# Cross attention: a separate buffer for the transposed probability blocks of odd score groups, with the matching waits moved

A Trainium2 kernel in raw Bass, reviewed for correctness before it was run.

## The reference

~~~python
import numpy as np
import jax
import jax.numpy as jnp
def _softmax(x, axis=-1):
    return jax.nn.softmax(x, axis=axis)
def _gelu(x):
    return jax.nn.gelu(x, approximate=True)
def _silu(x):
    return jax.nn.silu(x)
def _sigmoid(x):
    return jax.nn.sigmoid(x)
def _layernorm(x, axis=-1, eps=1e-05):
    m = jnp.mean(x, axis=axis, keepdims=True)
    v = jnp.var(x, axis=axis, keepdims=True)
    return (x - m) / jnp.sqrt(v + eps)
def _scatter_add(tgt, idx, src, axis=0):
    return tgt.at[idx].add(src)
def _segment_sum(src, seg, n):
    return jax.ops.segment_sum(src, seg, n)
kernel_name = 'mk_perceiver_d1_seqx_r2_2d3ca2'
def setup_inputs(seed: int=0):
    np.random.seed(seed)
    _w = jnp.asarray
    def _rec_inputs():
        import jax
        import jax.numpy as jnp
        _rk = jax.random.key(seed)
        x = -0.0002928 + 1 * jax.random.normal(jax.random.fold_in(_rk, 1), (64, 64, 512), jnp.float32)
        _lenS = 64 - jax.random.randint(jax.random.fold_in(_rk, 7), (64,), 0, max(1, 64 // 4) + 1, jnp.int32)
        _lenS2 = 512 - jax.random.randint(jax.random.fold_in(_rk, 8), (64,), 0, max(1, 512 // 4) + 1, jnp.int32)
        _ctx_1024P = jax.random.normal(jax.random.fold_in(_rk, 11), (64, 16, 512), jnp.float32)
        _ctx_1024c = jax.random.dirichlet(jax.random.fold_in(_rk, 511), 0.3 * jnp.ones((16,), jnp.float32), (64, 512))
        _ctx_1024t = jnp.einsum('bsk,bkd->bsd', _ctx_1024c, _ctx_1024P)
        _ctx_1024t = _ctx_1024t * jax.lax.rsqrt(jnp.mean(jnp.square(_ctx_1024t)) + 1e-12) * 0.953939
        ctx_1024 = -1.39393e-06 + 0.999914 * (_ctx_1024t + 0.3 * jax.random.normal(jax.random.fold_in(_rk, 611), (64, 512, 512), jnp.float32))
        _validS = jnp.arange(64)[None, :] < _lenS[:, None]
        _validS2 = jnp.arange(512)[None, :] < _lenS2[:, None]
        _causal = jnp.tril(jnp.ones((64, 64), dtype=bool))
        mask_1x1xSxS2_bk1 = jnp.broadcast_to(_validS2[0:1, None, None, :], (1, 1, 64, 512))
        return (x, ctx_1024, mask_1x1xSxS2_bk1)
    x, ctx_1024, mask_1x1xSxS2_bk1 = _rec_inputs()
    def _L0_xattn_setup():
        import jax, jax.numpy as jnp
        import numpy as np
        HEADS = 16
        D_MODEL = 512
        D_K = D_MODEL // HEADS
        B, S = (2, 1024)
        key = jax.random.key(seed)
        k = jax.random.split(key, 7)
        Q = jax.random.normal(k[0], (B, S, D_MODEL), dtype=jnp.float32)
        K = jax.random.normal(k[1], (B, S, D_MODEL), dtype=jnp.float32)
        V = jax.random.normal(k[2], (B, S, D_MODEL), dtype=jnp.float32)
        mask = jnp.triu(jnp.ones((S, S), dtype=bool), k=1)[None, None, :, :]
        scale = 1.0 / np.sqrt(D_MODEL)
        W_Q = jax.random.normal(k[3], (D_MODEL, D_MODEL), dtype=jnp.float32) * scale
        W_K = jax.random.normal(k[4], (D_MODEL, D_MODEL), dtype=jnp.float32) * scale
        W_V = jax.random.normal(k[5], (D_MODEL, D_MODEL), dtype=jnp.float32) * scale
        W_O = jax.random.normal(k[6], (D_MODEL, D_MODEL), dtype=jnp.float32) * scale
        return {'Q': Q, 'K': K, 'V': V, 'mask': mask, 'W_Q': W_Q, 'W_K': W_K, 'W_V': W_V, 'W_O': W_O}
    _L0_xattn_all = _L0_xattn_setup()
    _L0_xattn_in = {k: v for k, v in _L0_xattn_all.items() if k in ('W_Q', 'W_K', 'W_V', 'W_O')}
    del _L0_xattn_all
    def _L0_attn_setup():
        import jax, jax.numpy as jnp
        import numpy as np
        EMBED_DIM = 512
        NUM_HEADS = 16
        TOP_K = 64
        key = jax.random.key(seed)
        ks = jax.random.split(key, 9)
        B, S, E = (2, 1024, EMBED_DIM)
        sc = 1.0 / np.sqrt(E)
        inp = {'x': jax.random.normal(ks[0], (B, S, E), dtype=jnp.float32)}
        names = ['Wq', 'bq', 'Wk', 'bk', 'Wv', 'bv', 'Wo', 'bo']
        for i, n in enumerate(names):
            if n.startswith('W'):
                inp[n] = jax.random.normal(ks[i + 1], (E, E), dtype=jnp.float32) * sc
            else:
                inp[n] = jnp.zeros((E,), dtype=jnp.float32)
        return inp
    _L0_attn_all = _L0_attn_setup()
    _L0_attn_in = {k: v for k, v in _L0_attn_all.items() if k in ('Wq', 'bq', 'Wk', 'bk', 'Wv', 'bv', 'Wo', 'bo')}
    del _L0_attn_all
    def _L0_ffn_setup():
        import jax, jax.numpy as jnp
        import numpy as np
        EPS = 1e-05
        def _quantize(W):
            gamma = jnp.mean(jnp.abs(W))
            return jnp.clip(jnp.round(W / (gamma + EPS)), -1.0, 1.0)
        key = jax.random.key(seed)
        k_x, k_w1, k_b1, k_w2, k_b2 = jax.random.split(key, 5)
        n_embd = 512
        d_ff = 4 * n_embd
        B, S = (4, 2048)
        bound1 = 1.0 / np.sqrt(n_embd)
        bound2 = 1.0 / np.sqrt(d_ff)
        x = jax.random.normal(k_x, (B, S, n_embd), dtype=jnp.float32)
        W1 = jax.random.uniform(k_w1, (d_ff, n_embd), jnp.float32, -bound1, bound1)
        b1 = jax.random.uniform(k_b1, (d_ff,), jnp.float32, -bound1, bound1)
        W2 = jax.random.uniform(k_w2, (n_embd, d_ff), jnp.float32, -bound2, bound2)
        b2 = jax.random.uniform(k_b2, (n_embd,), jnp.float32, -bound2, bound2)
        return {'x': x, 'W1': W1, 'b1': b1, 'W2': W2, 'b2': b2}
    _L0_ffn_all = _L0_ffn_setup()
    _L0_ffn_in = {k: v for k, v in _L0_ffn_all.items() if k in ('W1', 'b1', 'W2', 'b2')}
    del _L0_ffn_all
    return {'x': x, 'ctx_1024': ctx_1024, 'mask_1x1xSxS2_bk1': mask_1x1xSxS2_bk1, 'L0_xattn_W_Q': _L0_xattn_in['W_Q'], 'L0_xattn_W_K': _L0_xattn_in['W_K'], 'L0_xattn_W_V': _L0_xattn_in['W_V'], 'L0_xattn_W_O': _L0_xattn_in['W_O'], 'L0_attn_Wq': _L0_attn_in['Wq'], 'L0_attn_bq': _L0_attn_in['bq'], 'L0_attn_Wk': _L0_attn_in['Wk'], 'L0_attn_bk': _L0_attn_in['bk'], 'L0_attn_Wv': _L0_attn_in['Wv'], 'L0_attn_bv': _L0_attn_in['bv'], 'L0_attn_Wo': _L0_attn_in['Wo'], 'L0_attn_bo': _L0_attn_in['bo'], 'L0_ffn_W1': _L0_ffn_in['W1'], 'L0_ffn_b1': _L0_ffn_in['b1'], 'L0_ffn_W2': _L0_ffn_in['W2'], 'L0_ffn_b2': _L0_ffn_in['b2']}
def reference(x, ctx_1024, mask_1x1xSxS2_bk1, L0_xattn_W_Q, L0_xattn_W_K, L0_xattn_W_V, L0_xattn_W_O, L0_attn_Wq, L0_attn_bq, L0_attn_Wk, L0_attn_bk, L0_attn_Wv, L0_attn_bv, L0_attn_Wo, L0_attn_bo, L0_ffn_W1, L0_ffn_b1, L0_ffn_W2, L0_ffn_b2):
    import jax
    import jax.numpy as jnp
    def _L0_xattn_ref(Q, K, V, mask, W_Q, W_K, W_V, W_O):
        import jax, jax.numpy as jnp
        import numpy as np
        HEADS = 16
        D_MODEL = 512
        D_K = D_MODEL // HEADS
        B, S = (2, 1024)
        q = Q @ W_Q.T
        k = K @ W_K.T
        v = V @ W_V.T
        def split(x):
            b, s, _ = x.shape
            return x.reshape(b, s, HEADS, D_K).transpose(0, 2, 1, 3)
        q, k, v = (split(q), split(k), split(v))
        e = jnp.einsum('bhqd,bhkd->bhqk', q, k) / jnp.sqrt(jnp.float32(D_K))
        e = jnp.where(mask, -jnp.inf, e)
        w = jax.nn.softmax(e, axis=-1)
        a = jnp.einsum('bhqk,bhkd->bhqd', w, v)
        b = a.shape[0]
        heads = a.transpose(0, 2, 1, 3).reshape(b, -1, D_MODEL)
        return heads @ W_O.T
    def _L0_attn_ref(x, Wq, bq, Wk, bk, Wv, bv, Wo, bo):
        import jax, jax.numpy as jnp
        import numpy as np
        EMBED_DIM = 512
        NUM_HEADS = 16
        TOP_K = 64
        B, S, E = x.shape
        H = NUM_HEADS
        D = E // H
        k = min(TOP_K, S)
        def proj(W, b):
            return (x @ W.T + b).reshape(B, S, H, D).transpose(0, 2, 1, 3)
        Q, K, V = (proj(Wq, bq), proj(Wk, bk), proj(Wv, bv))
        scores = jnp.einsum('bhqd,bhkd->bhqk', Q, K) / jnp.sqrt(jnp.float32(D))
        _, topi = jax.lax.top_k(scores, k)
        bb = jnp.arange(B)[:, None, None, None]
        hh = jnp.arange(H)[None, :, None, None]
        qq = jnp.arange(S)[None, None, :, None]
        sparse_mask = jnp.zeros_like(scores).at[bb, hh, qq, topi].set(1.0)
        attn = jax.nn.softmax(scores * sparse_mask, axis=-1)
        out = jnp.einsum('bhqk,bhkd->bhqd', attn, V)
        out = out.transpose(0, 2, 1, 3).reshape(B, S, E)
        return out @ Wo.T + bo
    def _L0_ffn_ref(x, W1, b1, W2, b2):
        import jax, jax.numpy as jnp
        import numpy as np
        EPS = 1e-05
        def _quantize(W):
            gamma = jnp.mean(jnp.abs(W))
            return jnp.clip(jnp.round(W / (gamma + EPS)), -1.0, 1.0)
        Wq1 = _quantize(W1)
        Wq2 = _quantize(W2)
        h = jax.nn.relu(jnp.einsum('bsd,fd->bsf', x, Wq1) + b1)
        out = jnp.einsum('bsf,df->bsd', h, Wq2) + b2
        return out
    x = x + _L0_xattn_ref(_layernorm(x, axis=-1), ctx_1024, ctx_1024, mask_1x1xSxS2_bk1, L0_xattn_W_Q, L0_xattn_W_K, L0_xattn_W_V, L0_xattn_W_O)
    x = x + _L0_attn_ref(_layernorm(x, axis=-1), L0_attn_Wq, L0_attn_bq, L0_attn_Wk, L0_attn_bk, L0_attn_Wv, L0_attn_bv, L0_attn_Wo, L0_attn_bo)
    x = x + _L0_ffn_ref(_layernorm(x, axis=-1), L0_ffn_W1, L0_ffn_b1, L0_ffn_W2, L0_ffn_b2)
    return x
_drawn_inputs = setup_inputs
def setup_inputs(seed=0):
    import zlib
    import numpy as np
    out = dict(_drawn_inputs(seed))
    spreads = {'L0_attn_bq': (0.0, 0.753),
     'L0_attn_bk': (0.0, 2.0),
     'L0_attn_bv': (0.0, 0.1),
     'L0_attn_bo': (0.0, 0.1)}
    factors = {'L0_ffn_b1': 44.529, 'L0_ffn_b2': 64.0}
    for name, (base, spread) in spreads.items():
        noise = np.random.default_rng([zlib.crc32(name.encode()), seed]).standard_normal(out[name].shape)
        drawn = base * np.exp(spread * noise) if base else spread * noise
        out[name] = jnp.asarray(drawn.astype(out[name].dtype))
    for name, factor in factors.items():
        out[name] = (out[name] * factor).astype(out[name].dtype)
    return out
~~~

## The kernel before

This version passed the check below.

Parts that the change does not touch are left out, as marked.

~~~python
from collections import namedtuple
from contextlib import ExitStack
import concourse.bass as bass
import concourse.mybir as mybir
F32 = mybir.dt.float32
F32R = mybir.dt.float32r
I32 = mybir.dt.int32
U8 = mybir.dt.uint8
ALU = mybir.AluOpType
ACT = mybir.ActivationFunctionType
AXIS = mybir.AxisListType
P = 128
BATCHES, SEQ, D, KEYS = 64, 64, 512, 512
HEADS = 16
DK = D // HEADS
DC = D // P
PAIRS = HEADS // 2
TOKENS = BATCHES * SEQ
FF = 4 * D
FC = FF // P
KEY_TILES = KEYS // P
SCORE_SCALE = float(DK) ** -0.5
MASKED = -1e30
LN_EPS = 1e-5
QUANT_EPS = 1e-5
# ... lines 26 to 48 left out
            return self.prologue.index(name)
        fewer = self.per - len(self.uses["last_but_one"]) if kind == "last" else 0
        n = self.uses[kind].index(name) if name else 0
        return self.first + self.per * u.off - fewer + n
    def at(self, u, name, kind="full"):
        j = self.before(u, name, kind)
        bank, earlier = j % self.banks, j // self.banks
        return bank, earlier if u is None else u.half * (2 * self.per // self.banks) + earlier
def run_steps(eng, units, step):
    step(Unit(0, 0), "full")
    step(Unit(0, 1), "full")
    with eng.Fori(1, units // 2 - 1) as half:
        step(Unit(half, 0), "full")
        step(Unit(half, 1), "full")
    step(Unit(units // 2 - 1, 0), "last_but_one")
    step(Unit(units // 2 - 1, 1), "last")
def build(nc, x, x_t, ctx, mask, w_cross, w_self, bq, bk, bv, bo, w1, b1, w2, b2,
          out):
    x1 = nc.dram_tensor("x1", (TOKENS, D), F32, kind="Internal").ap()
    x2 = nc.dram_tensor("x2", (TOKENS, D), F32, kind="Internal").ap()
    outer = ExitStack()
    with outer:
        def sem(name):
            return outer.enter_context(nc.semaphore(name))
        def sems(name):
            return [sem(f"{name}_{i}") for i in range(2)]
        def sb(stack, name, shape, dt=F32):
            return stack.enter_context(nc.sbuf_tensor(name, shape, dt))
        PJ_01 = [outer.enter_context(nc.psum_tensor(f"project_{i}", [P, 512], F32))[:]
                 for i in range(2)]
        S = outer.enter_context(nc.psum_tensor("scores", [P, 1024], F32))
        PT = outer.enter_context(nc.psum_tensor("project_23", [P, 1024], F32))
        PJ = PJ_01 + [PT[:, 0:512], PT[:, 512:1024]]
        PV = outer.enter_context(nc.psum_tensor("attended_t", [P, 2, 512], F32))
        LAST_O = CROSS_LAST_O = PV[:, 0, :]
        YB = [S[:, 0:512], S[:, 512:1024], PT[:, 0:512], PT[:, 512:1024]]
        ident = sb(outer, "ident", [P, P])
        ones = sb(outer, "ones", [P, P])
        minus_half = sb(outer, "minus_half", [P, 1])
        ln_eps = sb(outer, "ln_eps", [P, 1])
        flag_i = sb(outer, "only_last_tile", [1, 2], I32)
        stats = sb(outer, "ln_stats_buf", [P, 4, 6])
        stats_seen = sb(outer, "stats_seen", [1, 1])
        mean_var = sb(outer, "mean_var", [P, 4, 2])
        var_eps = sb(outer, "var_eps", [P, 4, 1])
        rstd = sb(outer, "rstd", [P, 4, 1])
        abs_sum = sb(outer, "abs_sum", [P, 2, FC])
        abs_total = sb(outer, "abs_total", [P, 2])
        thresh = sb(outer, "thresholds", [P, 2, 2])
        row_max = sb(outer, "row_max", [P, HEADS])
        exp_bias = sb(outer, "exp_bias", [P, 2, HEADS])
        row_sum = sb(outer, "row_sum", [P, HEADS])
        c_row_max = sb(outer, "cross_row_max", [P, 2, PAIRS])
        c_row_sum = sb(outer, "cross_row_sum", [P, 2, PAIRS])
        c_row_scale = sb(outer, "cross_row_scale", [P, 2, PAIRS])
        logit_scale = sb(outer, "logit_scale", [P, 2, 4])
        dk_col = sb(outer, "dk_column", [P, 1])
        row_scale = sb(outer, "row_scale", [P, HEADS])
        bq_sb = sb(outer, "bq_sb", [P, DC])
        bk_sb = sb(outer, "bk_sb", [P, DC])
        b1_sb = sb(outer, "b1_sb", [P, FC])
        with ExitStack() as st:
            ctx_raw_0 = sb(st, "ctx_raw_0", [P, 4, DC, P])
            ck_0 = sb(st, "cross_k_t_0", [P, DC, 4, P])
            cxt_raw = sb(st, "cross_xt_raw", [P, 4, DC, SEQ])
            cxt_hi = sb(st, "cross_xt_hi", [P, 4, DC, SEQ], F32R)
            cxt_lo = sb(st, "cross_xt_lo", [P, 4, DC, SEQ], F32R)
            cx_0 = sb(st, "cross_x_0", [P, 2, D])
            cq_t = sb(st, "cross_q_t", [P, DC, 4, SEQ])
            c_p2 = sb(st, "cross_probs_2", [P, 1024])
            ck_1 = sb(st, "cross_k_t_1", [P, DC, 4, P])
            cx_1 = sb(st, "cross_x_1", [P, 2, D])
            ck_t, cx = [ck_0, ck_1], [cx_0, cx_1]
            c_sp = sb(st, "cross_scores_probs", [P, 2048])
            c_p = [c_sp[:, 1024:2048], c_p2[:]]
            c_pt_0 = sb(st, "cross_probs_t_0", [P, 1024])
            cw_hi = sb(st, "cross_w_hi", [P, 4, DC, D], F32R)
            cw_lo = sb(st, "cross_w_lo", [P, 4, DC, D], F32R)
            ctx_raw_1 = sb(st, "ctx_raw_1", [P, 4, DC, P])
            ctx_raw = [ctx_raw_0, ctx_raw_1]
            ctx_hi = sb(st, "ctx_hi", [P, 2, 4, DC, P], F32R)
            ctx_lo = sb(st, "ctx_lo", [P, 2, 4, DC, P], F32R)
            cv = sb(st, "cross_v", [P, 2, 4, D])
            cat_hi = sb(st, "cross_at_hi", [P, DC, P], F32R)
            cat_lo = sb(st, "cross_at_lo", [P, DC, P], F32R)
            mask_bias = sb(st, "mask_bias", [P, KEYS])
            counts = sb(st, "mask_counts", [P, 4])
            c_s2 = sb(st, "cross_scores_2", [P, 1024])
            c_s = [c_sp[:, 0:1024], c_s2[:]]
            mask_u8 = sb(st, "mask_u8", [P, KEYS], U8)
            c_pt_1 = sb(st, "cross_probs_t_1", [P, 1024])
            c_pt = [c_pt_0, c_pt_1]
            mask_f = c_pt_0[:, 0:KEYS]
        with ExitStack() as st:
            w_raw = sb(st, "ff_w_raw", [P, 2, FC, 512])
        f_weights = ExitStack()
        outer.enter_context(f_weights)
        w1_q = sb(f_weights, "w1_ternary", [P, DC, FF], F32R)
        w2_q = sb(f_weights, "w2_ternary", [P, FC, D], F32R)
        with ExitStack() as st:
            sw_hi = sb(st, "self_w_hi", [P, 4, DC, D], F32R)
            with ExitStack() as raw:
                sw_raw = sb(raw, "self_w_raw", [P, 4, DC, D])
            sw_lo = sb(st, "self_w_lo", [P, 4, DC, D], F32R)
            sxn = sb(st, "self_x_norm", [P, 2, D])
            s_ln_t = sb(st, "self_blocks_t", [P, 2 * D])
            sxt_hi = sb(st, "self_xt_hi", [P, DC, 8, 32], F32R)
            sxt_lo = sb(st, "self_xt_lo", [P, DC, 8, 32], F32R)
            sv = sb(st, "self_v", [P, 2, 2, D])
            sx = sb(st, "self_x", [P, 2, 2, D])
            sk_t = sb(st, "self_k_t", [P, 2, DC, 4, SEQ])
            s_p = sb(st, "self_probs", [P, 1024])
            s_d = sb(st, "self_scores_shifted", [P, 1024])
            s_pt = sb(st, "self_probs_t", [P, 1024])
            f_scratch = sb(st, "ff_weight_scratch", [P, 512])
            sb(st, "self_gap_1", [P, D])
            sat_hi = sb(st, "self_at_hi", [P, DC, P], F32R)
            sat_lo = sb(st, "self_at_lo", [P, DC, P], F32R)
            sb(st, "self_gap_2", [P, 2692])
            bo_sb = sb(st, "bo_sb", [P, D])
            sb(st, "self_gap_3", [P, 512])
            sq_t = sb(st, "self_q_t", [P, 2, DC, 4, SEQ])
            sres = sb(st, "self_residual", [P, 2, 2, D])
            bv_sb = sb(st, "bv_sb", [P, D])
        with ExitStack() as st:
            fx = sb(st, "ff_x", [P, 2, 4, D])
            fxt_1 = sb(st, "ff_xt_1", [P, 2, DC, 2, 8, 32], F32R)
            fxt_0 = sb(st, "ff_xt_0", [P, 2, DC, 2, 8, 32], F32R)
            fres = sb(st, "ff_residual", [P, 2, 4, D])
            fxn_0 = sb(st, "ff_x_norm_0", [P, 2, D])
            f_ln_t = sb(st, "ff_blocks_t", [P, 2 * D])
            h_lo_b = sb(st, "hidden_lo_b", [P, 2, 512], F32R)
            sb(st, "ff_gap_0", [P, 3072])
            h_hi_a = sb(st, "hidden_hi_a", [P, 2, 512], F32R)
            h_raw = sb(st, "hidden", [P, 2, 512])
            h_lo_a = sb(st, "hidden_lo_a", [P, 2, 512], F32R)
            h_hi_b = sb(st, "hidden_hi_b", [P, 2, 512], F32R)
            sb(st, "ff_gap_1", [P, 5120])
            b2_sb = sb(st, "b2_sb", [P, D])
            sb(st, "ff_gap_2", [P, 8])
            fxn_1 = sb(st, "ff_x_norm_1", [P, 2, D])
            fxn = [fxn_0, fxn_1]
            h_hi = [t[:, i, :] for t in (h_hi_a, h_hi_b) for i in range(2)]
            h_lo = [t[:, i, :] for t in (h_lo_a, h_lo_b) for i in range(2)]
            fxt_hi = [t[:, 0] for t in (fxt_0, fxt_1)]
            fxt_lo = [t[:, 1] for t in (fxt_0, fxt_1)]
        const_ready = sem("const_ready")
        mask_in = sem("mask_in")
        mask_step = sem("mask_step")
        mask_counted = sem("mask_counted")
        flag_ready = sem("flag_ready")
        w_in = [sem(f"w_in_{n}") for n in range(4)]
        w_hi_ready = sem("w_hi_ready")
        w_lo_ready = sem("w_lo_ready")
        wq_sum = sem("wq_sum")
        wq_centred = sem("wq_centred")
        class Phase:
            def __init__(self, name):
                s = lambda n: sem(f"{name}_{n}")
                self.x_in = [s(f"x_in_{i}") for i in range(2)]
                self.stats = s("stats")
                self.agg = s("agg")
                self.eps = s("eps")
                self.rstd = s("rstd")
                self.xn = s("xn")
                self.res = s("residual")
                self.pj_full = [s(f"pj_full_{i}") for i in range(4)]
                self.pj_free = [s(f"pj_free_{i}") for i in range(4)]
                self.xt_hi = s("xt_hi")
                self.xt_lo = s("xt_lo")
                self.ln_t = s("ln_t")
                self.ln_in = s("ln_in")
                self.at_hi = s("at_hi")
                self.s_full = s("s_full")
                self.s_free = s("s_free")
                self.s_max = s("s_max")
                self.s_bias = s("s_bias")
                self.s_shifted = s("s_shifted")
                self.p_ready = s("p_ready")
                self.p_sum = s("p_sum")
                self.p_scale = s("p_scale")
                self.p_norm = s("p_norm")
                self.pt_full = s("pt_full")
                self.pt_ready = s("pt_ready")
                self.p_t = s("p_t")
                self.pt_in = [s(f"pt_in_{i}") for i in range(2)]
                self.pv_done = s("pv_done")
                self.at_lo = s("at_lo")
                self.stored = [s(f"stored_{i}") for i in range(2)]
        C = Phase("cross")
# ... lines 239 to 243 left out
        G = Phase("self")
# ... lines 245 to 280 left out
        W_ORDER = (1, 2, 0, 3)
        c_stages = [cv[:, 0].rearrange("p j d -> p (j d)"), cv[:, 1].rearrange("p j d -> p (j d)"),
                    ck_1[:].rearrange("p c j k -> p (c j k)"), c_sp[:]]
        WQ_SUMS = S[:, 512:1024]
        flat_w = lambda t, n: t[:, n].rearrange("p c d -> p (c d)")
# ... lines 286 to 342 left out
        S_UNITS, NT = TOKENS // (4 * SEQ), 2
# ... lines 344 to 371 left out
        S_FIRST, S_SECOND = Unit(0, 0), Unit(0, 1)
        SLOT = [(pair % 2) * 4 + pair // 2 for pair in range(PAIRS)]
# ... lines 374 to 391 left out
            return split_products(e, PJ[bank][:], [
                (tokens_of(sxt_hi, c, t * P, P), tokens_of(sxt_lo, c, t * P, P), sw_hi[:, 2, c, :], sw_lo[:, 2, c, :])
                for c in range(DC)], before_last)
        def self_maxima(e, u, t):
            rows = lambda a: a[:].rearrange("p (g k) -> p g k", g=HEADS)
            wait(e, G.s_full, total(u, NT, t + 1))
            wait(e, G.p_ready, total(u, NT, t))
            nc.vector.reduce_max(row_max[:], rows(S), AXIS.X).then_inc(G.s_max, 1)
            wait(e, G.s_max, total(u, NT, t + 1))
            nc.vector.tensor_tensor(rows(s_d), rows(S),
                                    row_max[:].unsqueeze(2).to_broadcast([P, HEADS, SEQ]),
                                    ALU.subtract).then_inc(G.s_shifted, 1)
        def self_score_products(half, t):
            for c in range(DC):
                for b in range(2):
                    for r in range(4):
                        rows, at = slice(DK * r, DK * r + DK), SEQ * (r % 2)
                        col = SLOT[2 * c + r // 2] * P + b * SEQ
                        last = nc.tensor.matmul(S[at:at + SEQ, col:col + SEQ],
                                                sq_t[rows, half, c, 2 * t + b, :],
                                                sk_t[rows, half, c, 2 * t + b, :],
                                                start=True, stop=True)
            return last
        def self_x_hi(e, v):
            wait(e, G.ln_in, total(v, 64, 64))
            nc.scalar.activation(sxt_hi[:], sx_chunks, ACT.Copy).then_inc(G.xt_hi, 1)
        def self_x_lo(e, v):
            wait(e, G.xt_hi, total(v, 1, 1))
            nc.vector.tensor_tensor(sxt_lo[:], sx_chunks, sxt_hi[:].bitcast(F32), ALU.subtract) \
                .then_inc(G.xt_lo, 1)
        def self_qk_copy(bank, half, name):
            n = int(name[1])
            dst, bias = (sq_t, bq_sb) if name[0] == "Q" else (sk_t, bk_sb)
            for i in range(2):
                last = nc.scalar.activation(
                    dst[:, half, 2 * n + i, :, :].rearrange("p b s -> p (b s)"),
                    PJ[bank][:, 256 * i:256 * i + 256], ACT.Identity,
                    bias=bias[:, 2 * n + i:2 * n + i + 1])
            return last
        def self_k1_copy(bank, half):
            for i in range(2):
                last = nc.vector.tensor_scalar(
                    sk_t[:, half, 2 + i, :, :].rearrange("p b s -> p (b s)"),
                    PJ[bank][:, 256 * i:256 * i + 256], bk_sb[:, 2 + i:3 + i], None, ALU.add)
            return last
        def self_v_copy(bank, half, t):
            return nc.vector.tensor_tensor(sv[:, half, t, :], PJ[bank][:], bv_sb[:], ALU.add)
        CROSS_FILLER, PE_FILLER = 0, 0
        class Cross:
            def __init__(self, kt):
                self.kt, self.b = kt, 4 // kt
                self.units = BATCHES // self.b
                self.tokens = self.b * SEQ
                self.nt = max(1, self.b // 2)
                self.tp = min(P, self.tokens)
                two = self.nt == 2
                full = (["K0", "K1", "K2", "K3", "V0", "V1", "V2"]
                        + ["O0"] * two + ["Q0", "Q1", "V3", f"O{self.nt - 1}"])
                self.banks = Banks(
                    [f"K{i}" for i in range(4)] + [f"V{i}" for i in range(4)] + ["Q0", "Q1"],
                    full, full,
                    ["k0", "k1", "q0", "q1", "v0", "v1"] + ["O0"] * two, 4 if two else 2)
                self.batch = (lambda q: q) if kt == 1 else (lambda q: 0)
                self.slot = ((lambda pair: (pair % 2) * 4 + pair // 2) if kt == 1 else
                             (lambda pair: pair % 2))
                self.x = x.rearrange("(u t p) d -> u t p d", t=self.nt, p=self.tp)
                self.x1 = x1.rearrange("(u t p) d -> u t p d", t=self.nt, p=self.tp)
                self.x_t = x_t.rearrange("(u b) p n -> u b p n", b=self.b)
                self.ctx = (ctx.rearrange("(u b) k p n -> u b k p n", b=self.b)[:, :, 3]
                            if kt == 1 else ctx)
                self.attended_t = lambda t: PV[:, t, 0:DC * self.tp].rearrange("p (c s) -> p c s", c=DC)
                self.tile_of = (lambda q: q // 2) if two else (lambda q: 0)
        def cross_sync(e, K):
            def load_ctx(v):
                wait(e, ctx_lo_ready, total(v, 1, -1))
                for j in range(4):
                    e.dma_start(ctx_raw[parity(v)][:, j, :, :].rearrange("p c k -> p (c k)"),
                                K.ctx[number(v), j]).then_inc(ctx_in[parity(v)], 16)
            def load_x(v):
                for t in range(K.nt):
                    e.dma_start(cx[parity(v)][0:K.tp, t, :], K.x[number(v), t]) \
                        .then_inc(C.x_in[parity(v)], 16)
            def load_xt(v):
                wait(e, xt_lo, total(v, 1))
                for b in range(K.b):
                    e.dma_start(cxt_raw[:, b, :, :].rearrange("p c s -> p (c s)"),
                                K.x_t[number(v), b]).then_inc(xt_in, 16)
            def probs_gather(u, q):
                wait(e, C.p_t, total(u, 4, q + 1))
                wait(e, C.pv_done, total(u, 4, max(q - 1, 0)))
                for a in range(4):
                    e.dma_start(c_pt[q % 2][:, 256 * a:256 * a + 256],
                                c_s[q % 2][32 * a:32 * a + 32, :]).then_inc(C.pt_in[q % 2], 16)
            def store(u, t, kind):
                bank, before = K.banks.at(u, f"O{t}", kind)
                wait(e, C.pj_free[bank], before + 1)
                e.dma_start(K.x1[number(u), t], cx[parity(u)][0:K.tp, t, :]) \
                    .then_inc(C.stored[parity(u)], 16)
            def store_previous(u, kind):
                if is_unit(u, 0):
                    return
                p = later(u, -1)
                store(p, K.nt - 1, "last_but_one" if kind == "last" else "full")
                if kind != "last":
                    wait(e, C.stored[parity(p)], total_of_parity(p, 16 * K.nt, 16 * K.nt))
                    load_x(later(u, 1))
            def step(u, kind):
                if kind == "last":
                    last_step(u)
                    return
                ahead = kind == "full"
                if ahead:
                    load_ctx(later(u, 2))
                else:
                    bank, before = K.banks.at(later(u, -1), "V3")
                    e.wait_ge(C.pj_free[bank], before + 1)
                    for i in range(2):
                        e.wait_ge(C.stored[i], 16 * K.nt * (K.units // 2 - 2))
                    load_self_x(e, S_FIRST)
                    load_self_x(e, S_SECOND)
                    for dst, src in ((bq_sb, bq), (bk_sb, bk), (b1_sb, b1)):
                        e.dma_start(dst[:], src).then_inc(self_bias_in, 16)
                probs_gather(u, 0)
                store_previous(u, kind)
                probs_gather(u, 1)
                if ahead:
                    load_xt(later(u, 2))
                else:
                    bank, before = K.banks.at(u, "K3", kind)
                    e.wait_ge(C.pj_free[bank], before + 1)
                    load_self_w(e, 1)
                probs_gather(u, 2)
                probs_gather(u, 3)
                if K.nt == 2:
                    store(u, 0, kind)
                if not ahead:
                    self_ln_gather(e, S_FIRST)
                    bank, before = K.banks.at(u, "Q1", kind)
                    e.wait_ge(C.pj_free[bank], before + 1)
                    load_self_w(e, 0)
                    bank, before = K.banks.at(u, "V3", kind)
                    e.wait_ge(C.pj_free[bank], before + 1)
                    load_self_w(e, 2)
                    for dst, src in ((bv_sb, bv), (bo_sb, bo)):
                        e.dma_start(dst[:], src.unsqueeze(0).to_broadcast([P, D])) \
                            .then_inc(self_bias_in, 16)
            def last_step(u):
                probs_gather(u, 0)
                store_previous(u, "last")
                probs_gather(u, 1)
                self_ln_gather(e, S_SECOND)
                probs_gather(u, 2)
                probs_gather(u, 3)
                if K.nt == 2:
                    store(u, 0, "last")
                load_self_x(e, Unit(1, 0))
                e.wait_ge(C.stored[0], 16 * K.nt * K.units // 2)
                e.dma_start(w_raw[:, 0].rearrange("p k n -> p (k n)"), w1).then_inc(fw_in[0], 16)
                e.wait_ge(cross_o_free, 1)
                e.dma_start(K.x1[number(u), K.nt - 1], cx[parity(u)][0:K.tp, K.nt - 1, :]) \
                    .then_inc(C.stored[parity(u)], 16)
                load_self_w(e, 3)
            load_ctx(Unit(0, 0))
            load_cross_w(e, 1)
            load_xt(Unit(0, 0))
            load_x(Unit(0, 0))
            for n in range(2, 4):
                load_cross_w(e, n)
            load_ctx(Unit(0, 1))
            load_x(Unit(0, 1))
            load_xt(Unit(0, 1))
            run_steps(e, K.units, step)
            for i in range(2):
                e.wait_ge(C.stored[i], 16 * K.nt * K.units // 2)
        def cross_pe(e, K):
            def begin(u, name, kind="full"):
                bank, before = K.banks.at(u, name, kind)
                wait(e, C.pj_free[bank], before)
                return bank
            def k_proj(u, v, m):
                bank = begin(u, f"K{m}")
                if m == 0:
                    wait(e, ctx_lo_ready, total(v, 1, 1))
                w = slice(m * P, m * P + P)
                split_products(e, PJ[bank][:], [
# ... lines 577 to 608 left out
            def attend(u, q):
                t = K.tile_of(q)
                if q == 0 or t != K.tile_of(q - 1):
                    wait(e, C.at_lo, total(u, K.nt, t + 1 - K.nt))
                wait(e, C.pt_in[q % 2], total(u, 128, 64 * (q // 2 + 1)))
                probs_t = c_pt[q % 2][:].rearrange("p (a i r) -> p a i r", a=4, r=32)
                for i in range(HEADS // K.kt):
# ... lines 616 to 732 left out
        def cross_act(e, K):
# ... lines 734 to 756 left out
            def exponentials(u, q):
                wait(e, C.s_bias, total(u, 4, q + 1))
                width, buf = K.kt * P, q % 2
                for g in range(PAIRS // K.kt):
                    cols = slice(g * width, g * width + width)
                    last = nc.scalar.activation(
                        c_p[buf][:, cols], c_s[buf][:, cols], ACT.Exp,
                        bias=exp_bias[:, buf, g:g + 1],
                        scale=logit_scale[:, parity(u), K.batch(q):K.batch(q) + 1],
# ... lines 766 to 772 left out
            def split_ctx(v):
                wait(e, ctx_in[parity(v)], total_of_parity(v, 64, 64))
                nc.scalar.activation(ctx_hi[:, parity(v)].rearrange("p j c k -> p (j c k)"),
                                     ctx_raw[parity(v)][:].rearrange("p j c k -> p (j c k)"),
                                     ACT.Copy).then_inc(ctx_hi_ready, 1)
            def step(u, kind):
                more, ahead = kind != "last", kind == "full"
                v = later(u, 1)
                if not more:
                    last_step(u)
                    return
                exponentials(u, 0)
                keys_out(u, v, 0)
                exponentials(u, 1)
                keys_out(u, v, 1)
                x_hi(v)
                keys_out(u, v, 2)
                if ahead:
                    split_ctx(later(u, 2))
                exponentials(u, 2)
                keys_out(u, v, 3)
                if K.nt == 2:
                    a_hi(u, 0)
                exponentials(u, 3)
                if not ahead:
                    self_w_hi(e, 1)
                queries_out(u, 0)
                queries_out(u, 1)
                if not ahead:
                    self_x_hi(e, S_FIRST)
                a_hi(u, K.nt - 1)
            def last_step(u):
                exponentials(u, 0)
                self_w_hi(e, 0)
                self_qk_out(u, "K0")
                exponentials(u, 1)
                self_w_hi(e, 2)
                self_qk_out(u, "Q0")
                exponentials(u, 2)
                self_qk_out(u, "Q1")
                if K.nt == 2:
                    a_hi(u, 0)
                exponentials(u, 3)
                full(u, "v1", "last")
                self_x_hi(e, S_SECOND)
                a_hi(u, K.nt - 1)
            first = Unit(0, 0)
            split_ctx(first)
            cross_w_hi(e, 1)
            keys_out(None, first, 0)
            keys_out(None, first, 1)
            x_hi(first)
            keys_out(None, first, 2)
            keys_out(None, first, 3)
            cross_w_hi(e, 2)
            cross_w_hi(e, 3)
            queries_out(None, 0)
            queries_out(None, 1)
            split_ctx(later(first, 1))
            run_steps(e, K.units, step)
        def cross_dve(e, K):
            def full(u, name, kind="full"):
                bank, before = K.banks.at(u, name, kind)
                wait(e, C.pj_full[bank], before + 1)
                return bank
            def ln_statistics(v):
                wait(e, C.x_in[parity(v)], total_of_parity(v, 16 * K.nt, 16 * K.nt))
                for t in range(K.nt):
                    nc.vector.bn_stats(stats[0:K.tp, t, :], cx[parity(v)][0:K.tp, t, :]) \
                        .then_inc(C.stats, 1)
            def ln_aggregate(v):
                for t in range(K.nt):
                    nc.vector.bn_aggr(mean_var[0:K.tp, t, :], stats[0:K.tp, t, :]) \
                        .then_inc(C.agg, 1)
            def x_lo(v):
                wait(e, C.xt_hi, total(v, 1, 1))
                flat = lambda a: a[:, 0:K.b].rearrange("p b c s -> p (b c s)")
                nc.vector.tensor_tensor(flat(cxt_lo), flat(cxt_raw), flat(cxt_hi).bitcast(F32),
                                        ALU.subtract).then_inc(xt_lo, 1)
            def a_lo(u, t):
                wait(e, C.at_hi, total(u, K.nt, t + 1))
                nc.vector.tensor_tensor(cat_lo[:, :, 0:K.tp], K.attended_t(t),
                                        cat_hi[:, :, 0:K.tp].bitcast(F32),
                                        ALU.subtract).then_inc(C.at_lo, 1)
            def values_out(u, v, j):
                bank = full(u, f"V{j}")
                nc.vector.tensor_copy(cv[:, parity(v), j, :], PJ[bank][:]) \
                    .then_inc(C.pj_free[bank], 1)
            groups, n_keys = PAIRS // K.kt, K.kt * P
            def maxima(u, q):
                rows = lambda a: a[:].rearrange("p (g k) -> p g k", g=groups)
                wait(e, C.s_full, total(u, 4, q + 1))
                wait(e, C.pt_in[q % 2], total(u, 128, 64 * (q // 2)))
                nc.vector.tensor_tensor(
                    rows(c_s[q % 2]), rows(S),
                    mask_bias[:, KEYS - n_keys:KEYS].unsqueeze(1).to_broadcast([P, groups, n_keys]),
                    ALU.add).then_inc(C.s_free, 1)
                wait(e, C.s_free, total(u, 4, q + 1))
                nc.vector.reduce_max(c_row_max[:, q % 2, 0:groups], rows(c_s[q % 2]), AXIS.X) \
                    .then_inc(C.s_max, 1)
                wait(e, C.s_max, total(u, 4, q + 1))
                if q == 0:
                    wait(e, C.rstd, total(u, 4, 4))
                nc.vector.tensor_scalar(
                    exp_bias[:, q % 2, 0:groups], c_row_max[:, q % 2, 0:groups],
                    logit_scale[:, parity(u), K.batch(q):K.batch(q) + 1], -1.0,
                    ALU.mult, ALU.mult).then_inc(C.s_bias, 1)
            def divide(u, q):
                divide_by_sums(e, C, lambda k: total(u, 4, q + k), groups,
                               c_row_sum[:, q % 2, 0:groups], c_row_scale[:, q % 2, 0:groups],
                               c_p[q % 2])
            def probs_blocks(u, q):
                wait(e, C.p_norm, total(u, 4, q + 1))
                nc.vector.transpose(
                    c_s[q % 2].rearrange("p (j i r) -> p i j r", j=4, r=32),
                    c_p[q % 2].rearrange("p (i j k) -> p i j k", j=4, k=32)).then_inc(C.p_t, 1)
            def residual(u, t, kind="full"):
                bank = full(u, f"O{t}", kind)
                nc.vector.tensor_tensor(cx[parity(u)][0:K.tp, t, :], PJ[bank][0:K.tp, :],
                                        cx[parity(u)][0:K.tp, t, :], ALU.add) \
                    .then_inc(C.pj_free[bank], 1)
            def split_ctx(v):
                wait(e, ctx_hi_ready, total(v, 1, 1))
                flat = lambda a: a.rearrange("p j c k -> p (j c k)")
                nc.vector.tensor_tensor(flat(ctx_lo[:, parity(v)]), flat(ctx_raw[parity(v)][:]),
                                        flat(ctx_hi[:, parity(v)]).bitcast(F32),
                                        ALU.subtract).then_inc(ctx_lo_ready, 1)
            def step(u, kind):
                more, ahead = kind != "last", kind == "full"
                v = later(u, 1)
                if not more:
                    last_step(u)
                    return
                maxima(u, 0)
                maxima(u, 1)
                divide(u, 0)
                probs_blocks(u, 0)
                if not is_unit(u, 0):
                    residual(later(u, -1), K.nt - 1)
                divide(u, 1)
                probs_blocks(u, 1)
                maxima(u, 2)
                x_lo(v)
                maxima(u, 3)
                values_out(u, v, 0)
                divide(u, 2)
                probs_blocks(u, 2)
                if K.nt == 2:
                    a_lo(u, 0)
                ln_statistics(v)
                wait(e, C.stats, total(v, K.nt, K.nt))
                nc.vector.tensor_copy(stats_seen[:], stats[0:1, 0, 0:1])
                ln_aggregate(v)
                divide(u, 3)
                probs_blocks(u, 3)
                values_out(u, v, 1)
                if not ahead:
                    self_statistics(S_FIRST)
                values_out(u, v, 2)
                if K.nt == 2:
                    residual(u, 0, kind)
                if ahead:
                    split_ctx(later(u, 2))
                else:
                    self_ln_normalise(e, S_FIRST)
                    self_ln_transpose(e, S_FIRST)
                    self_w_lo(nc.vector, 1)
                    self_x_lo(e, S_FIRST)
                a_lo(u, K.nt - 1)
                values_out(u, v, 3)
            def self_statistics(w):
                e.wait_ge(C.rstd, 4 * K.units)
                self_ln_statistics(e, w)
                e.wait_ge(G.stats, total(w, NT, NT))
                self_ln_aggregate(e)
            def self_values_out(u, t):
                bank = full(u, f"v{t}", "last")
                self_v_copy(bank, 0, t).then_inc(C.pj_free[bank], 1)
            def last_step(u):
                maxima(u, 0)
                maxima(u, 1)
                divide(u, 0)
                probs_blocks(u, 0)
                self_w_lo(nc.vector, 0)
                residual(later(u, -1), K.nt - 1, "last_but_one")
                divide(u, 1)
                probs_blocks(u, 1)
                bank = full(u, "k1", "last")
                e.wait_ge(self_bias_in, 80)
                self_k1_copy(bank, 0).then_inc(C.pj_free[bank], 1)
                maxima(u, 2)
                self_statistics(S_SECOND)
                maxima(u, 3)
                self_ln_normalise(e, S_SECOND)
                self_ln_transpose(e, S_SECOND)
                divide(u, 2)
                probs_blocks(u, 2)
                self_values_out(u, 0)
                if K.nt == 2:
                    a_lo(u, 0)
                divide(u, 3)
                probs_blocks(u, 3)
                self_values_out(u, 1)
                if K.nt == 2:
                    residual(u, 0, "last")
                self_x_lo(e, S_SECOND)
                self_maxima(e, S_FIRST, 0)
# ... lines 980 to 1040 left out
        F_UNITS, FT, LEAD = TOKENS // (4 * P), 4, 2
        f_x2 = x2.rearrange("(u t p) d -> u t p d", t=FT, p=P)
        f_out = out.rearrange("(u t p) d -> u t p d", t=FT, p=P)
        W_SUMS = PV[:, 0, 0:2]
# ... lines 1045 to 1058 left out
        TERNARY_EARLY = S_UNITS - 4
# ... lines 1060 to 1107 left out
        LAST_TILE, ALL_TILES = Cross(1), Cross(KEY_TILES)
        block = outer.enter_context(nc.Block())
        s_full_uses = ["Q0", "Q1", "K0", "K1", "V0", "V1", "O0", "O1"]
        SB = Banks([], s_full_uses,
                   ["Q0", "Q1", "K0", "K1", "O0", "O1"], ["V0", "V1", "O0"])
        F_FIRST = Unit(0, 0)
# ... lines 1114 to 1648 left out
def kernel(x, ctx_1024, mask_1x1xSxS2_bk1, L0_xattn_W_Q, L0_xattn_W_K, L0_xattn_W_V, L0_xattn_W_O,
# ... lines 1650 to 1678 left out
    args = [nc.dram_tensor(f"in_{n}", v.shape, mybir.dt.from_np(v.dtype), kind="ExternalInput").ap()
            for n, v in arrays.items()]
    out = nc.dram_tensor("out", (TOKENS, D), F32, kind="ExternalOutput").ap()
# ... lines 1682 to 1685 left out
~~~

## The change

Odd score groups stop sharing one buffer between the masked scores and the transposed probability blocks. A new `c_blocks_1` receives the blocks, so the mask add of an odd group can write `c_s[1]` without waiting for the earlier gather DMA to drain. The wait on `C.pt_in[1]` moves from `maxima` to `probs_blocks`, just before the transpose that reuses the block buffer. Even groups keep the shared half of `c_sp` and their old wait.

~~~diff
--- before.py
+++ after.py
@@ -137,8 +137,10 @@
             c_s = [c_sp[:, 0:1024], c_s2[:]]
             mask_u8 = sb(st, "mask_u8", [P, KEYS], U8)
             c_pt_1 = sb(st, "cross_probs_t_1", [P, 1024])
             c_pt = [c_pt_0, c_pt_1]
+            c_blocks_1 = sb(st, "cross_blocks_1", [P, 1024])
+            c_blocks = [c_sp[:, 0:1024], c_blocks_1[:]]
             mask_f = c_pt_0[:, 0:KEYS]
         with ExitStack() as st:
             w_raw = sb(st, "ff_w_raw", [P, 2, FC, 512])
         f_weights = ExitStack()
@@ -480,9 +482,9 @@
                 wait(e, C.p_t, total(u, 4, q + 1))
                 wait(e, C.pv_done, total(u, 4, max(q - 1, 0)))
                 for a in range(4):
                     e.dma_start(c_pt[q % 2][:, 256 * a:256 * a + 256],
-                                c_s[q % 2][32 * a:32 * a + 32, :]).then_inc(C.pt_in[q % 2], 16)
+                                c_blocks[q % 2][32 * a:32 * a + 32, :]).then_inc(C.pt_in[q % 2], 16)
             def store(u, t, kind):
                 bank, before = K.banks.at(u, f"O{t}", kind)
                 wait(e, C.pj_free[bank], before + 1)
                 e.dma_start(K.x1[number(u), t], cx[parity(u)][0:K.tp, t, :]) \
@@ -861,9 +863,10 @@
             groups, n_keys = PAIRS // K.kt, K.kt * P
             def maxima(u, q):
                 rows = lambda a: a[:].rearrange("p (g k) -> p g k", g=groups)
                 wait(e, C.s_full, total(u, 4, q + 1))
-                wait(e, C.pt_in[q % 2], total(u, 128, 64 * (q // 2)))
+                if q % 2 == 0:
+                    wait(e, C.pt_in[0], total(u, 128, 64 * (q // 2)))
                 nc.vector.tensor_tensor(
                     rows(c_s[q % 2]), rows(S),
                     mask_bias[:, KEYS - n_keys:KEYS].unsqueeze(1).to_broadcast([P, groups, n_keys]),
                     ALU.add).then_inc(C.s_free, 1)
@@ -882,10 +885,12 @@
                                c_row_sum[:, q % 2, 0:groups], c_row_scale[:, q % 2, 0:groups],
                                c_p[q % 2])
             def probs_blocks(u, q):
                 wait(e, C.p_norm, total(u, 4, q + 1))
+                if q % 2:
+                    wait(e, C.pt_in[1], total(u, 128, 64 * (q // 2)))
                 nc.vector.transpose(
-                    c_s[q % 2].rearrange("p (j i r) -> p i j r", j=4, r=32),
+                    c_blocks[q % 2].rearrange("p (j i r) -> p i j r", j=4, r=32),
                     c_p[q % 2].rearrange("p (i j k) -> p i j k", j=4, k=32)).then_inc(C.p_t, 1)
             def residual(u, t, kind="full"):
                 bank = full(u, f"O{t}", kind)
                 nc.vector.tensor_tensor(cx[parity(u)][0:K.tp, t, :], PJ[bank][0:K.tp, :],
~~~

## The check

The check is the build for the chip, then a run in the instruction-level simulator with its race detector on. The run must end, and the outputs must be finite and agree with the reference within bounds. The ways it can end:

A. it passes
B. a data race: two accesses to the same memory (SBUF, PSUM or DRAM) that nothing orders, a PSUM bank conflict among them
C. a semaphore race: a wait that different increments can meet, or an increment or clear that is not ordered with a wait and can change what the wait sees
D. deadlock or hang: instructions wait on each other for ever, whether the build finds the cycle, the simulator stops, or the run times out
E. NaN or inf turns up in an output or on the way
F. wrong values: finite, but they differ from the reference by more than the check allows
G. a read of memory that was never written or still holds another tile's data, or an access out of bounds
H. the build refuses the kernel: no space, an operand or instruction that the hardware rules do not allow, or a check of the builder such as low-precision accumulation
I. the chip stops the program with an error

## The review, before the run

**Counts on `C.pt_in[1]`.** Groups 1 and 3 each send four gathers of 16, so 128 per unit. The moved wait, `wait(e, C.pt_in[1], total(u, 128, 64 * (q // 2)))`, asks for 128u at q=1 and 128u+64 at q=3. The next gather needs the `p_t` that this same transpose raises, so no other increment can meet the wait and there is no cycle. Safe.

**`c_s[1]` reused without the wait.** `maxima(u, 3)` overwrites what `exponentials(u, 1)` reads on ScalarE. `divide(u, 1)` stands earlier in VectorE's order and must have waited for those exponentials. `maxima(u+1, 1)` follows `divide(u, 3)` likewise. Safe.

**`c_p[1]`.** `exponentials(u, 3)` overwrites what `transpose(u, 1)` reads. The old path ran through `pt_in[1]`. A path that remains is VectorE order up to the `s_bias` increment. `self_k1_copy` already lets one increment on the second instruction cover the first, so this form is accepted. Safe.

**Gather and transpose of `c_blocks_1` inside cross attention.** `p_t` orders write before read, and the moved wait orders read before the next write. Shapes match the old `c_s[1]` views. Even groups are unchanged.

**Placement.** The cross, self and feed-forward stacks overlay one another, so every new tensor needs its address checked. In fp32 words per partition from the common base:

- The cross stack puts `cw_hi` at 16384 and `cw_lo` at 24576, `cat_hi` at 47104, and `mask_bias` at 48128.
- From there 512 + 4 (`counts`) + 1024 (`c_s2`) + 128 (`mask_u8`) + 1024 (`c_pt_1`) = 2692, so the old stack ended at about 50820.
- The new `c_blocks_1` takes about 50820 to 51844.
- The self stack starts at 16384, after `w1_q` and `w2_q`. `sat_lo` ends at 48128, and `self_gap_2` of 2692 covers the old cross tail.
- `bo_sb` therefore sits at about 50820 to 51332, followed by `self_gap_3` to about 51844.

The first half of `c_blocks_1` is `bo_sb`. The edit did not touch the self stack. `sq_t` starts at about 51844 and is clear, and the self stack already reaches about 56452, so space does not run out.

**Lifetimes of the two.** `bo_sb` is loaded at the end of the last-but-one cross step: `for dst, src in ((bv_sb, bv), (bo_sb, bo))`. The gather of (that unit, q=3) is finished by then, because the wait on V3's `pj_free` follows `a_lo`, hence `attend(u, 3)`. The last unit then still runs `probs_blocks(u, 1)` and `probs_blocks(u, 3)`, which write probabilities over the bias.

Neither transpose waits for the load directly: `e.wait_ge(self_bias_in, 80)` on VectorE comes after `probs_blocks(u, 1)`. ScalarE's `self_qk_out(u, "K0")` stands before `exponentials(u, 1)` and may hold a wait on the same semaphore. That would order the load before the transpose, but the bias would still be destroyed.

**Readers of `bo_sb`.** The residual `sres` needs x plus `bo`. The VectorE cross steps contain no such add, and a bias along the free dimension is not a ScalarE bias. `sx` of the first self unit is reloaded by `load_self_x(e, Unit(1, 0))` inside sync's last step, so its residual is probably computed early, most likely on GpSimd. Its natural waits are `G.x_in` and `self_bias_in`, neither of which orders it against the two last transposes. A read of `bo_sb` on one engine beside a VectorE write to the same bytes is a race. If hidden waits order everything, `bo` is wrong for most self units and the output is finite but wrong.

**Numerics and uninitialised reads.** Nothing else changes. The first transpose writes all of `c_blocks_1` before any gather.

Least trusted place: `c_blocks_1 = sb(st, "cross_blocks_1", [P, 1024])` against `bo_sb`.

Chances: A 3%, B 71%, C 1%, D 1%, E 1%, F 21%, G 1%, H 1%, I 0%.

Forecast: B

## The result

The version read memory that it had not written, or went out of bounds.

~~~text
RuntimeError: Attempt to read data for sbuf tensor bo_sb (id: 78) accessed memory that's potentially conflicting with
  - cross_blocks_1 (line 76, 
~~~

## The repair

A later version passed the same check. Against the failing version:

~~~diff
--- before.py
+++ after.py
@@ -132,20 +132,18 @@
             cat_hi = sb(st, "cross_at_hi", [P, DC, P], F32R)
             cat_lo = sb(st, "cross_at_lo", [P, DC, P], F32R)
             mask_bias = sb(st, "mask_bias", [P, KEYS])
             counts = sb(st, "mask_counts", [P, 4])
             c_s2 = sb(st, "cross_scores_2", [P, 1024])
             c_s = [c_sp[:, 0:1024], c_s2[:]]
             mask_u8 = sb(st, "mask_u8", [P, KEYS], U8)
             c_pt_1 = sb(st, "cross_probs_t_1", [P, 1024])
             c_pt = [c_pt_0, c_pt_1]
-            c_blocks_1 = sb(st, "cross_blocks_1", [P, 1024])
-            c_blocks = [c_sp[:, 0:1024], c_blocks_1[:]]
             mask_f = c_pt_0[:, 0:KEYS]
         with ExitStack() as st:
             w_raw = sb(st, "ff_w_raw", [P, 2, FC, 512])
         f_weights = ExitStack()
         outer.enter_context(f_weights)
         w1_q = sb(f_weights, "w1_ternary", [P, DC, FF], F32R)
         w2_q = sb(f_weights, "w2_ternary", [P, FC, D], F32R)
         with ExitStack() as st:
             sw_hi = sb(st, "self_w_hi", [P, 4, DC, D], F32R)
@@ -166,18 +164,19 @@
             sb(st, "self_gap_1", [P, D])
             sat_hi = sb(st, "self_at_hi", [P, DC, P], F32R)
             sat_lo = sb(st, "self_at_lo", [P, DC, P], F32R)
             sb(st, "self_gap_2", [P, 2692])
             bo_sb = sb(st, "bo_sb", [P, D])
             sb(st, "self_gap_3", [P, 512])
             sq_t = sb(st, "self_q_t", [P, 2, DC, 4, SEQ])
             sres = sb(st, "self_residual", [P, 2, 2, D])
             bv_sb = sb(st, "bv_sb", [P, D])
+        c_blocks = [c_s[0], sq_t[:, 1].rearrange("p c b s -> p (c b s)")]
         with ExitStack() as st:
             fx = sb(st, "ff_x", [P, 2, 4, D])
             fxt_1 = sb(st, "ff_xt_1", [P, 2, DC, 2, 8, 32], F32R)
             fxt_0 = sb(st, "ff_xt_0", [P, 2, DC, 2, 8, 32], F32R)
             fres = sb(st, "ff_residual", [P, 2, 4, D])
             fxn_0 = sb(st, "ff_x_norm_0", [P, 2, D])
             f_ln_t = sb(st, "ff_blocks_t", [P, 2 * D])
             h_lo_b = sb(st, "hidden_lo_b", [P, 2, 512], F32R)
             sb(st, "ff_gap_0", [P, 3072])
~~~

## Which parts matter

Each of these was run through the same check:

- only the part of the repair at lines 175 to 175 (from `with ExitStack() as st:`) of the failing version: passed the check

## Why

**The fault.** The new line `c_blocks_1 = sb(st, "cross_blocks_1", [P, 1024])` takes bytes past the old end of the cross stack. Those bytes are not free to the end of cross attention, because `bo_sb` sits there and is loaded before the last cross unit is done.

**The addresses**, in fp32 words per partition, from the common base of the overlaid stacks:

- In the cross stack, `mask_bias` starts at 48128. The tensors 512 + 4 + 1024 + 128 + 1024 bring the old end to about 50820. `c_blocks_1` occupies about 50820 to 51844.
- In the self stack, `sat_lo` ends at 48128. `sb(st, "self_gap_2", [P, 2692])` spans that old cross tail. `bo_sb` occupies about 50820 to 51332, and `self_gap_3` the 512 words to about 51844.

So the first half of `c_blocks_1` is `bo_sb`, word for word. The second half falls on a gap and harms nothing.

**The order of events.**

1. In the last-but-one cross step the sync engine loads `for dst, src in ((bv_sb, bv), (bo_sb, bo))`.
2. In VectorE's `last_step`, `e.wait_ge(self_bias_in, 80)` stands after `probs_blocks(u, 1)` and before `probs_blocks(u, 3)`. The five loads printed in the sync engine's last-but-one step (bq, bk, b1, bv, bo) give 5 × 16 = 80. As far as the printed increments go, `bo_sb` has therefore landed before the last transpose.
3. `probs_blocks(u, 3)` then writes all 1024 columns of `c_blocks[1]`, the bias bytes included. No later load of `bo_sb` is printed.
4. A later read of `bo_sb` finds bytes that belong to `cross_blocks_1`, and the simulator refuses it: "Attempt to read data for sbuf tensor bo_sb (id: 78) accessed memory that's potentially conflicting with".

**The repair.** The line that cures it is `c_blocks = [c_s[0], sq_t[:, 1].rearrange("p c b s -> p (c b s)")]`, placed after the self stack. The closures `probs_gather` and `probs_blocks` then use the rebound name. Alone, it passed the check.

`sq_t[:, 1]` is 4 × 4 × 64 = 1024 words, at about 52868 to 53892. That is past the cross stack, whether or not `c_blocks_1` is allocated, and past `bo_sb`. The printed copies of self projections done ahead in the last cross step go to half 0: `self_k1_copy(bank, 0)` and `self_v_copy(bank, 0, t)`. The blocks now go to bytes that no printed instruction uses for self attention at that time, so the repair removes the overwrite rather than hiding it.

Deleting `c_blocks_1` and the first `c_blocks` is only tidying. In the partial run that tensor was still allocated over `bo_sb`, but nothing wrote it. The overlap of addresses did no harm without the write. `c_s[0]` is the same view as `c_sp[:, 0:1024]`. The waits on `C.pt_in` moved by the change are not in the repair at all and stand in the passing version.

**What is not settled.** The instruction that reads `bo_sb` is in lines left out, and the tool text is cut off within its first entry. Whether the reader is ordered against both late transposes is not shown. Which of the two transposes the tool names is not shown either. The first self uses of `sq_t[:, 1]` are also left out, and the passing run with the race detector on is the evidence that they come late enough.

## On a chip

Yes, by the code: the transpose in the last cross unit would write probabilities over the loaded output bias, and self attention would then add those to its result with no error raised. This rests on the address arithmetic, on the order of the load, the wait on 80 and `probs_blocks(u, 3)`, and on the tool's report for the later read, whose instruction is in lines left out; no run on a chip is shown.

## The review in hindsight

The review named the cause: it worked out that "The first half of `c_blocks_1` is `bo_sb`" and that the last unit's transposes write over the loaded bias. It chose another letter, B, with 1% on G.

The step that led to B is "A read of `bo_sb` on one engine beside a VectorE write to the same bytes is a race." That the two were unordered was guessed from a reader it could not see, and the run does not settle it.

The fallback, "If hidden waits order everything, `bo` is wrong for most self units and the output is finite but wrong", skipped the check that comes before any comparison of values. A read through `bo_sb` of bytes last written through another tensor is refused. The paragraph on uninitialised reads looked only at `c_blocks_1` and never asked who owned the bytes under `bo_sb`.

The review quoted `e.wait_ge(self_bias_in, 80)` but placed it only after `probs_blocks(u, 1)`. It also stands before `probs_blocks(u, 3)`, so the load is ordered before that transpose and the bytes end up owned by `cross_blocks_1`. That pointed to a stale-owner read even with all accesses ordered.

## What to carry to other kernels

When a tensor is appended to one of several overlaid stacks, add up the word offsets of the other stacks at that address, and list which of those tensors are live, or are written, while the new one is written or still to be read. Gap tensors whose size equals another stack's tail, such as 2692 words here, suggest that the layout was fitted to it and that growth may hit the next neighbour. If an overwrite of a loaded tensor is ordered, this simulator can stop at the next read through the old name, before any comparison of outputs.
